# A change to a kernel

A Trainium2 kernel in raw Bass. Each change is traced through the code before it is run; then its result is given, and at the end why.

## The inputs

From the reference program:

~~~python
kernel_name = 'mk_prb_d1_jaxref_r8_12df89'
_drawn_inputs = setup_inputs
def setup_inputs(seed: int=0):
    np.random.seed(seed)
    _w = jnp.asarray
    def _L0_attn_setup():
        import jax, jax.numpy as jnp
        import numpy as np
        B, T, C = (64, 32, 128)
        N_HEAD, HEAD_SIZE, KV_RANK = (16, 64, 128)
        BLOCK_SIZE = 32
        key = jax.random.key(seed)
        ks = jax.random.split(key, 5)
        HD = N_HEAD * HEAD_SIZE
        def init(k, shape):
            fan_in = shape[0]
            bound = 1.0 / np.sqrt(fan_in)
            return jax.random.uniform(k, shape, jnp.float32, -bound, bound)
        return {'x': jax.random.normal(ks[0], (B, T, C), jnp.float32), 'w_kv_down': init(ks[1], (C, KV_RANK)), 'w_kv_up': init(ks[2], (KV_RANK, 2 * HD)), 'w_q': init(ks[3], (C, HD)), 'w_out': init(ks[4], (HD, C))}
    _L0_attn_in = _L0_attn_setup()
    def _L0_ffn_setup():
        import jax, jax.numpy as jnp
        import numpy as np
        B, T, D, E, H = (8, 256, 128, 8, 32)
        LN_EPS = 1e-05
        key = jax.random.key(seed)
        ks = jax.random.split(key, 4)
        return {'x': jax.random.normal(ks[0], (B, T, D), dtype=jnp.float32), 'Wg': jax.random.normal(ks[1], (E, D), dtype=jnp.float32) * 0.02, 'ln_scale': jnp.ones((E, D), dtype=jnp.float32), 'ln_bias': jnp.zeros((E, D), dtype=jnp.float32), 'W1': jax.random.normal(ks[2], (E, D, H), dtype=jnp.float32) * 0.02, 'b1': jnp.zeros((E, H), dtype=jnp.float32), 'W2': jax.random.normal(ks[3], (E, H, D), dtype=jnp.float32) * 0.02, 'b2': jnp.zeros((E, D), dtype=jnp.float32)}
    _L0_ffn_in = _L0_ffn_setup()
    _d = {'L0_attn_x': _L0_attn_in['x'], 'L0_attn_w_kv_down': _L0_attn_in['w_kv_down'], 'L0_attn_w_kv_up': _L0_attn_in['w_kv_up'], 'L0_attn_w_q': _L0_attn_in['w_q'], 'L0_attn_w_out': _L0_attn_in['w_out'], 'L0_ffn_Wg': _L0_ffn_in['Wg'], 'L0_ffn_ln_scale': _L0_ffn_in['ln_scale'], 'L0_ffn_ln_bias': _L0_ffn_in['ln_bias'], 'L0_ffn_W1': _L0_ffn_in['W1'], 'L0_ffn_b1': _L0_ffn_in['b1'], 'L0_ffn_W2': _L0_ffn_in['W2'], 'L0_ffn_b2': _L0_ffn_in['b2']}
    _x0 = _d['L0_attn_x']
    _d['L0_attn_x'] = jax.random.normal(jax.random.fold_in(jax.random.key(seed), 1), (4, 512, 128), dtype=_x0.dtype)
    del _x0
    return _d
def setup_inputs(seed=0):
    import zlib
    import numpy as np
    out = dict(_drawn_inputs(seed))
    spreads = {'L0_ffn_ln_scale': (1.0, 0.6),
     'L0_ffn_ln_bias': (0.0, 0.8),
     'L0_ffn_b1': (0.0, 0.8),
     'L0_ffn_b2': (0.0, 0.1)}
    factors = {'L0_attn_w_q': 8.0, 'L0_ffn_W1': 4.001, 'L0_ffn_W2': 3.646}
    for name, (base, spread) in spreads.items():
        noise = np.random.default_rng([zlib.crc32(name.encode()), seed]).standard_normal(out[name].shape)
        drawn = base * np.exp(spread * noise) if base else spread * noise
        out[name] = jnp.asarray(drawn.astype(out[name].dtype))
    for name, factor in factors.items():
        out[name] = (out[name] * factor).astype(out[name].dtype)
    return out
~~~

## The kernel

This version passes the check below.

~~~python
import concourse.bass as bass
from concourse import mybir
from contextlib import ExitStack
F32 = mybir.dt.float32
F32R = mybir.dt.float32r
BF16 = mybir.dt.bfloat16
ALU = mybir.AluOpType
ACT = mybir.ActivationFunctionType
P = 128
NEG = -1.0e30
LN_EPS = 1e-5
def attention_and_experts(nc, x, w_kv_down, w_kv_up, w_q, w_out, wg, ln_scale, ln_bias, w1, b1, w2, b2, out):
    B, T, C = x.shape
    HD = w_q.shape[1]
    E, _, HID = w1.shape
    DH = 64
    PAIRS = HD // P
    TT = T // P
    NT = B * TT
    TOK = B * T
    G = E * HID // P
    EG = E // G
    UNITS = PAIRS * B
    SCALE = float(DH) ** -0.5
    assert C == P and T == 512 and w_kv_down.shape[1] == P and B == 4
    with ExitStack() as ctx:
        def sb(name, shape, dt=F32):
            return ctx.enter_context(nc.sbuf_tensor(name, shape, dt))
        def bank(name):
            return ctx.enter_context(nc.psum_tensor(name, [P, 512], F32))
        def sem(name):
            return ctx.enter_context(nc.semaphore(name))
        yT = sb("yT", [P, PAIRS, TOK])
        xn = yT[:, 7, :].rearrange("p (t c) -> p t c", c=C)
        xhat = yT[:, 6, :].rearrange("p (t c) -> p t c", c=C)
        xnT = yT[:, 5, :]
        xhatT = yT[:, 4, :]
        kv_up = yT[:, 3, :]
        wq_raw = yT[:, 2, 0:HD]
        w1_sb, w1s, w1b = (yT[:, 2, HD + n * E * HID:HD + (n + 1) * E * HID].rearrange("p (e h) -> p e h", e=E)
                           for n in range(3))
        x_sb = yT[:, 1, :].rearrange("p (t c) -> p t c", c=C)
        mask_new = yT[0:E, 0, :]
        wd, wdT = yT[:, 2, TOK - 2 * P:TOK - P], yT[:, 2, TOK - P:TOK]
        xh = sb("xh", [P, TOK], F32R)
        xl = sb("xl", [P, TOK], F32R)
        w_all = sb("w_all", [P, PAIRS, 6, P], F32R)
        w_qk = sb("w_qk", [P, 4, P], F32R)
        w_v = sb("w_v", [P, 2, P], F32R)
        gT = sb("gT", [P, G, TOK])
        mask_kept = nc.dram_tensor("mask_kept", [E, TOK], F32).ap()
        w2_sb = sb("w2_sb", [P, G, C])
        b2_sb = sb("b2_sb", [E, C])
        rows8 = sb("rows8", [E, 3, C])
        cols8 = sb("cols8", [P, 3, E])
        b1_rows = sb("b1_rows", [G, P])
        bias_h = sb("bias_h", [P, G])
        ident = sb("ident", [P, P])
        identb = sb("identb", [P, P], BF16)
        neg_kq = sb("neg_kq", [P, P], BF16)
        neg_qk = sb("neg_qk", [P, 512])
        ones = sb("ones", [P, DH])
        ones_r = sb("ones_r", [P, P], F32R)
        expand = sb("expand", [E, E * HID])
        order = sb("order", [P, E])
        stats = sb("stats", [P, NT, 6])
        mv = sb("mv", [P, NT, 2])
        nrm = sb("nrm", [P, 4, NT])
        logit = sb("logit", [P, NT, E])
        pick = sb("pick", [P, NT, E])
        best = sb("best", [P, 2, NT])
        QS = [[sb(f"QS{i}{h}", [P, 512], F32R) for h in range(2)] for i in range(2)]
        KD = [[sb(f"KD{i}{h}", [P, 512], F32R) for h in range(2)] for i in range(2)]
        KL = [[sb(f"KL{i}{h}", [P, 512], F32R) for h in range(2)] for i in range(2)]
        QM = [[sb(f"QM{i}{h}", [P, 512], F32R) for h in range(2)] for i in range(2)]
        PR = [[sb(f"PR{i}{h}", [P, 1280]) for h in range(2)] for i in range(2)]
        PS = [[sb(f"PS{i}{h}", [P, 384]) for h in range(2)] for i in range(2)]
        VS = [sb(f"VS{i}", [P, 512]) for i in range(4)]
        DG = [sb(f"DG{h}", [P, TT, P], F32R) for h in range(2)]
        mx = [sb(f"mx{h}", [P, TT]) for h in range(2)]
        scratch = sb("scratch", [P, 512])
        rden = sb("rden", [P, 512])
        wout_sb = PR[0][1][:, 0:PAIRS * C].rearrange("p (r c) -> p r c", c=C)
        x_again = [PR[0][0][:, 0:512], PR[0][0][:, 512:1024], VS[2][:], VS[0][:]]
        res = [VS[1], scratch]
        maskT = xl[0:E, :].bitcast(F32)
        st_a, st_b, st_c = bank("st_a"), bank("st_b"), bank("st_c")
        bd, be = bank("bd"), bank("be")
        bq, bk = bank("bq"), bank("bk")
        by = bank("by")
        d_x = [sem(f"d_x{b}") for b in range(B)]
        d_wd = sem("d_wd")
        d_kv = sem("d_kv")
        d_wq = sem("d_wq")
        d_small = sem("d_small")
        d_late = sem("d_late")
        d_mask = sem("d_mask")
        d_xa = [sem(f"d_xa{b}") for b in range(B)]
        d_wqk = sem("d_wqk")
        d_wv = sem("d_wv")
        d_out = [sem(f"d_out{i}") for i in range(2)]
        g_const = sem("g_const")
        g_step = sem("g_step")
        v_step = sem("v_step")
        p_wdT = sem("p_wdT")
        v_wdT = sem("v_wdT")
        p_fold = sem("p_fold")
        a_fold = sem("a_fold")
        v_fold = sem("v_fold")
        v_var = sem("v_var")
        a_std = sem("a_std")
        v_xn = sem("v_xn")
        p_xnT = sem("p_xnT")
        a_xnT = sem("a_xnT")
        v_xnT = sem("v_xnT")
        v_xhat = sem("v_xhat")
        p_xhatT = sem("p_xhatT")
        v_xhatT = sem("v_xhatT")
        p_rows = sem("p_rows")
        v_cols = sem("v_cols")
        p_bias = sem("p_bias")
        v_bias = sem("v_bias")
        p_logit = sem("p_logit")
        v_mask = sem("v_mask")
        p_hid = sem("p_hid")
        a_hid = sem("a_hid")
        p_maskT = sem("p_maskT")
        v_maskT = sem("v_maskT")
        p_exp = sem("p_exp")
        v_gm = sem("v_gm")
        s_q, s_k, s_v = sem("s_q"), sem("s_k"), sem("s_v")
        a_q, a_k, a_v = sem("a_q"), sem("a_k"), sem("a_v")
        v_q, v_k = sem("v_q"), sem("v_k")
        s_x, v_x = sem("s_x"), sem("v_x")
        v_turn = sem("v_turn")
        g_d, s_m, a_m = sem("g_d"), sem("s_m"), sem("a_m")
        s_st, a_e = sem("s_st"), sem("a_e")
        g_s1 = sem("g_s1")
        g_s = sem("g_s")
        s_y, s_l = sem("s_y"), sem("s_l")
        v_r, v_n = sem("v_r"), sem("v_n")
        s_o, v_o = sem("s_o"), sem("v_o")
        x_v = x.rearrange("b (j p) c -> p (b j) c", p=P)
        out_v = out.rearrange("b (j p) c -> p (b j) c", p=P)
        block = ctx.enter_context(nc.Block())
        tbank = [st_a, st_b, st_c, by]
        mbank = [bd, be, bq, bk]
        @block.sync
        def _(sp):
            sp.dma_start(wd, w_kv_down).then_inc(d_wd, 16)
            for b in range(B):
                sp.dma_start(x_sb[:, b * TT:(b + 1) * TT, :], x_v[:, b * TT:(b + 1) * TT, :]).then_inc(d_x[b], 16)
            sp.dma_start(kv_up, w_kv_up).then_inc(d_kv, 16)
            sp.dma_start(wq_raw, w_q).then_inc(d_wq, 16)
            sp.dma_start(rows8[:, 0, :], wg).then_inc(d_small, 16)
            sp.dma_start(rows8[:, 1, :], ln_scale).then_inc(d_small, 16)
            sp.dma_start(rows8[:, 2, :], ln_bias).then_inc(d_small, 16)
            sp.dma_start(b1_rows[:], b1.rearrange("(g e) h -> g (e h)", g=G)).then_inc(d_small, 16)
            sp.dma_start(w1_sb, w1.rearrange("e d h -> d e h")).then_inc(d_small, 16)
            sp.dma_start(w2_sb[:], w2.rearrange("(g e) h c -> (e h) g c", g=G)).then_inc(d_late, 16)
            sp.dma_start(b2_sb[:], b2).then_inc(d_late, 16)
            sp.wait_ge(v_maskT, B)
            sp.dma_start(mask_kept, mask_new).then_inc(d_mask, 16)
            sp.wait_ge(a_fold, 5)
            sp.wait_ge(v_fold, 5)
            sp.dma_start(w_qk[:].bitcast(F32), w_all[:, 0, 0:4, :].bitcast(F32)).then_inc(d_wqk, 16)
            sp.dma_start(w_v[:].bitcast(F32), w_all[:, 0, 4:6, :].bitcast(F32)).then_inc(d_wv, 16)
            sp.wait_ge(d_mask, 16)
            with sp.Fori(1, PAIRS) as p:
                sp.wait_ge(s_k, B * p)
                sp.dma_start(w_qk[:].bitcast(F32), w_all[:, p, 0:4, :].bitcast(F32)).then_inc(d_wqk, 16)
                sp.wait_ge(s_v, B * p)
                sp.dma_start(w_v[:].bitcast(F32), w_all[:, p, 4:6, :].bitcast(F32)).then_inc(d_wv, 16)
            sp.wait_ge(s_l, UNITS - 1)
            sp.dma_start(wout_sb, w_out.rearrange("(r p) c -> p r c", p=P)).then_inc(d_late, 16)
            sp.dma_start(maskT, mask_kept).then_inc(d_late, 16)
            for b in range(B):
                sp.dma_start(x_again[b].rearrange("p (t c) -> p t c", c=C), x_v[:, b * TT:(b + 1) * TT, :]).then_inc(d_xa[b], 16)
            for b in range(B):
                sp.wait_ge(v_o, b + 1)
                sp.dma_start(out_v[:, b * TT:(b + 1) * TT, :],
                             res[b % 2][:].rearrange("p (t c) -> p t c", c=C)).then_inc(d_out[b % 2], 16)
            for i in range(2):
                sp.wait_ge(d_out[i], 16 * B // 2)
        @block.gpsimd
        def _(pool):
            done = [0]
            def ordered(ins):
                done[0] += 1
                ins.then_inc(g_step, 1)
                pool.wait_ge(g_step, done[0])
            ordered(nc.gpsimd.memset(ident[:], 0.0))
            nc.gpsimd.affine_select(out=ident[:], in_=ident[:], compare_op=ALU.not_equal, fill=1.0, base=0,
                                    pattern=[[-1, P]], channel_multiplier=1).then_inc(g_const, 1)
            ordered(nc.gpsimd.memset(identb[:], 0.0))
            nc.gpsimd.affine_select(out=identb[:], in_=identb[:], compare_op=ALU.not_equal, fill=1.0, base=0,
                                    pattern=[[-1, P]], channel_multiplier=1).then_inc(g_const, 1)
            ordered(nc.gpsimd.memset(neg_kq[:], 0.0))
            nc.gpsimd.affine_select(out=neg_kq[:], in_=neg_kq[:], compare_op=ALU.is_ge, fill=NEG, base=0,
                                    pattern=[[1, P]], channel_multiplier=-1).then_inc(g_const, 1)
            ordered(nc.gpsimd.memset(neg_qk[:], 0.0))
            nc.gpsimd.affine_select(out=neg_qk[:, 384:512], in_=neg_qk[:, 384:512], compare_op=ALU.is_ge,
                                    fill=NEG, base=0, pattern=[[-1, P]], channel_multiplier=1).then_inc(g_const, 1)
            ordered(nc.gpsimd.memset(expand[:], 0.0))
            nc.gpsimd.affine_select(out=expand[:].rearrange("e (f h) -> e f h", f=E),
                                    in_=expand[:].rearrange("e (f h) -> e f h", f=E),
                                    compare_op=ALU.not_equal, fill=1.0, base=0,
                                    pattern=[[-1, E], [0, HID]], channel_multiplier=1).then_inc(g_const, 1)
            nc.gpsimd.memset(ones[:], 1.0)
            nc.gpsimd.memset(ones_r[:].bitcast(F32), 1.0)
            for e in range(E):
                last = nc.gpsimd.memset(order[:, e:e + 1], float(E - e))
            ordered(last)
            for i in range(2):
                ordered(nc.gpsimd.memset(KL[i][0][DH:P, :].bitcast(F32), -1.0 / DH))
                last = nc.gpsimd.memset(KL[i][1][0:DH, :].bitcast(F32), -1.0 / DH)
                if i == 0:
                    ordered(last)
            last.then_inc(g_const, 1)
            pool.wait_ge(g_const, 6)
            nsum = [0]
            def diagonal(u, h):
                pool.wait_ge(v_x, 3 * (2 * u + h + 1))
                nc.gpsimd.tensor_tensor(DG[h][:], ident[:].unsqueeze(1).to_broadcast([P, TT, P]),
                                        mx[h][:].unsqueeze(2).to_broadcast([P, TT, P]),
                                        ALU.mult).then_inc(g_d, 1)
            def sums(u, i, h):
                pr, ps = PR[i][h], PS[i][h]
                pool.wait_ge(a_e, 3 * (2 * u + h + 1))
                base = 2 * (2 * u + h)
                nc.gpsimd.tensor_tensor(ps[:, 0:384], pr[:, 128:512], pr[:, 512:896], ALU.add).then_inc(g_s1, 1)
                pool.wait_ge(g_s1, base + 1)
                nc.gpsimd.tensor_tensor(ps[:, 128:384], ps[:, 128:384], pr[:, 1024:1280], ALU.add).then_inc(g_s1, 1)
                pool.wait_ge(g_s1, base + 2)
                nc.gpsimd.tensor_tensor(ps[:, 256:384], ps[:, 256:384], pr[:, 896:1024], ALU.add).then_inc(g_s, 1)
            def step(u, i, first=False, last=False):
                if not first:
                    sums(u, i, 0)
                    sums(u, i, 1)
                if not last:
                    diagonal(u + 1, 0)
                    diagonal(u + 1, 1)
            step(-1, 1, first=True)
            for b in range(B):
                step(b, b % 2)
            with pool.Fori(1, PAIRS - 1) as p:
                for b in range(B):
                    step(B * p + b, b % 2)
            for b in range(B):
                step(B * (PAIRS - 1) + b, b % 2, last=b == B - 1)
        @block.scalar
        def _(act):
            for n in range(4):
                act.wait_ge(p_fold, n + 1)
                o = (2, 4)[n // 2]
                dst = w_all[:, 4 * (n % 2):4 * (n % 2) + 4, o, :]
                nc.scalar.activation(dst, mbank[n][:].rearrange("p (r c) -> p r c", c=P), ACT.Copy).then_inc(a_fold, 1)
            act.wait_ge(d_wq, 16)
            nc.scalar.activation(w_all[:, :, 0, :], wq_raw.rearrange("p (r c) -> p r c", c=P), ACT.Copy,
                                 scale=SCALE).then_inc(a_fold, 1)
            for k in range(2):
                act.wait_ge(v_var, k + 1)
                nc.scalar.activation(nrm[:, 1, :], nrm[:, 0, :], ACT.Sqrt).then_inc(a_std, 1)
                if k == 0:
                    for b in range(B):
                        act.wait_ge(p_xnT, b + 1)
                        nc.scalar.activation(xh[:, b * T:(b + 1) * T], tbank[b][:], ACT.Copy).then_inc(a_xnT, 1)
            act.wait_ge(v_bias, 1)
            for n in range(G * B):
                g, b = n // B, n % B
                act.wait_ge(p_hid, n + 1)
                nc.scalar.activation(gT[:, g, b * T:(b + 1) * T], mbank[n % 4][:], ACT.Gelu,
                                     bias=bias_h[:, g:g + 1]).then_inc(a_hid, 1)
            def high_parts(u, i):
                act.wait_ge(s_q, u + 1)
                nc.scalar.activation(QS[i][0][0:DH, :], bq[0:DH, :], ACT.Copy)
                nc.scalar.activation(QS[i][1][DH:P, :], bq[DH:P, :], ACT.Copy).then_inc(a_q, 1)
            def high_keys(u, i):
                act.wait_ge(s_k, u + 1)
                nc.scalar.activation(KD[i][0][0:DH, :], bk[0:DH, :], ACT.Copy)
                nc.scalar.activation(KD[i][0][DH:P, :], bk[0:DH, :], ACT.Copy)
                nc.scalar.activation(KD[i][1][0:DH, :], bk[DH:P, :], ACT.Copy)
                nc.scalar.activation(KD[i][1][DH:P, :], bk[DH:P, :], ACT.Copy).then_inc(a_k, 1)
            def values(u, s):
                act.wait_ge(s_v, u + 1)
                nc.scalar.activation(VS[s][:], by[:], ACT.Copy).then_inc(a_v, 1)
            def max_rows(u, i, h):
                act.wait_ge(s_m, 2 * u + h + 1)
                rows = slice(DH, P) if h == 0 else slice(0, DH)
                nc.scalar.activation(QM[i][h][rows, :], (be, bd)[h][rows, :], ACT.Copy).then_inc(a_m, 1)
            def exps(u, i, h):
                for n, (src, c0, w) in enumerate(((st_a, 0, 512), (st_b, 512, 512), (st_c, 1024, 256))):
                    act.wait_ge(s_st, 3 * (2 * u + h) + n + 1)
                    nc.scalar.activation(PR[i][h][:, c0:c0 + w], src[:, 0:w], ACT.Exp).then_inc(a_e, 1)
            def step(u, b, first=False, more=True, far=True):
                i = b % 2
                if not first:
                    exps(u, i, 0)
                if more:
                    values(u + 1, (b + 1) % 4)
                if not first:
                    exps(u, i, 1)
                if far:
                    high_parts(u + 2, i)
                if more:
                    max_rows(u + 1, 1 - i, 0)
                if far:
                    high_keys(u + 2, i)
                if more:
                    max_rows(u + 1, 1 - i, 1)
            high_parts(0, 0)
            high_keys(0, 0)
            step(-1, 3, first=True)
            for b in range(B):
                step(b, b)
            with act.Fori(1, PAIRS - 1) as p:
                for b in range(B):
                    step(B * p + b, b)
            for b in range(B):
                step(B * (PAIRS - 1) + b, b, more=b < B - 1, far=b < B - 2)
        @block.vector
        def _(dve):
            done = [0]
            def ordered(ins):
                done[0] += 1
                ins.then_inc(v_step, 1)
                dve.wait_ge(v_step, done[0])
            dve.wait_ge(g_const, 6)
            def layer_norm(k, src, dst, signal):
                for t in range(NT):
                    if k == 0 and t % TT == 0:
                        dve.wait_ge(d_x[t // TT], 16)
                    last = nc.vector.bn_stats(stats[:, t, :], src[:, t, :])
                ordered(last)
                for t in range(NT):
                    last = nc.vector.bn_aggr(mv[:, t, :], stats[:, t, :])
                ordered(last)
                var, r, t2 = nrm[:, 0, :], nrm[:, 2, :], nrm[:, 3, :]
                nc.vector.tensor_scalar(var, mv[:, :, 1], LN_EPS, None, ALU.add).then_inc(v_var, 1)
                dve.wait_ge(a_std, k + 1)
                ordered(nc.vector.reciprocal(r, nrm[:, 1, :]))
                ordered(nc.vector.tensor_tensor(t2, r, r, ALU.mult))
                ordered(nc.vector.tensor_tensor(t2, t2, var, ALU.mult))
                ordered(nc.vector.tensor_scalar(t2, t2, -0.5, 1.5, ALU.mult, ALU.add))
                ordered(nc.vector.tensor_tensor(r, r, t2, ALU.mult))
                for t in range(NT):
                    last = nc.vector.tensor_scalar(dst[:, t, :], src[:, t, :], mv[:, t, 0:1], nrm[:, 2, t:t + 1],
                                                   ALU.subtract, ALU.mult)
                    if t == NT - 1:
                        last.then_inc(signal, 1)
                dve.wait_ge(signal, 1)
            dve.wait_ge(p_wdT, 1)
            nc.vector.tensor_copy(wdT, by[:, 0:P]).then_inc(v_wdT, 1)
            layer_norm(0, x_sb, xn, v_xn)
            for n in range(4):
                dve.wait_ge(a_fold, n + 1)
                o = (2, 4)[n // 2]
                rs = slice(4 * (n % 2), 4 * (n % 2) + 4)
                nc.vector.tensor_tensor(w_all[:, rs, o + 1, :], mbank[n][:].rearrange("p (r c) -> p r c", c=P),
                                        w_all[:, rs, o, :].bitcast(F32), ALU.subtract).then_inc(v_fold, 1)
            dve.wait_ge(a_fold, 5)
            nc.vector.scalar_tensor_tensor(out=w_all[:, :, 1, :], in0=wq_raw.rearrange("p (r c) -> p r c", c=P),
                                           scalar=SCALE, in1=w_all[:, :, 0, :].bitcast(F32), op0=ALU.mult,
                                           op1=ALU.subtract).then_inc(v_fold, 1)
            for b in range(B):
                c = slice(b * T, (b + 1) * T)
                dve.wait_ge(a_xnT, b + 1)
                nc.vector.tensor_tensor(xl[:, c], tbank[b][:], xh[:, c].bitcast(F32), ALU.subtract)
                nc.vector.tensor_copy(xnT[:, c], tbank[b][:]).then_inc(v_xnT, 1)
            layer_norm(1, xn, xhat, v_xhat)
            dve.wait_ge(p_rows, 1)
            nc.vector.tensor_copy(cols8[:].rearrange("p a e -> p (a e)"), mbank[0][:, 0:3 * E]).then_inc(v_cols, 1)
            dve.wait_ge(v_cols, 1)
            dve.wait_ge(d_small, 16 * 5)
            nc.vector.tensor_tensor(w1s, w1_sb, cols8[:, 1, :].unsqueeze(2).to_broadcast([P, E, HID]), ALU.mult)
            nc.vector.tensor_tensor(w1b, w1_sb, cols8[:, 2, :].unsqueeze(2).to_broadcast([P, E, HID]),
                                    ALU.mult).then_inc(v_cols, 1)
            for b in range(B):
                dve.wait_ge(p_xhatT, b + 1)
                nc.vector.tensor_copy(xhatT[:, b * T:(b + 1) * T], tbank[b][:]).then_inc(v_xhatT, 1)
            dve.wait_ge(p_bias, 1)
            nc.vector.tensor_copy(bias_h[:], mbank[1][:, 0:G]).then_inc(v_bias, 1)
            dve.wait_ge(p_logit, 1)
            ordered(nc.vector.tensor_copy(logit[:].rearrange("p t e -> p (t e)"), mbank[2][:, 0:NT * E]))
            ordered(nc.vector.tensor_reduce(best[:, 0, :], logit[:], mybir.AxisListType.X, ALU.max))
            ordered(nc.vector.tensor_tensor(pick[:], logit[:], best[:, 0, :].unsqueeze(2).to_broadcast([P, NT, E]),
                                            ALU.is_ge))
            ordered(nc.vector.tensor_tensor(pick[:], pick[:], order[:].unsqueeze(1).to_broadcast([P, NT, E]),
                                            ALU.mult))
            ordered(nc.vector.tensor_reduce(best[:, 1, :], pick[:], mybir.AxisListType.X, ALU.max))
            nc.vector.tensor_tensor(pick[:], pick[:], best[:, 1, :].unsqueeze(2).to_broadcast([P, NT, E]),
                                    ALU.is_ge).then_inc(v_mask, 1)
            for b in range(B):
                dve.wait_ge(p_maskT, b + 1)
                nc.vector.tensor_copy(mask_new[:, b * T:(b + 1) * T], tbank[b][0:E, :]).then_inc(v_maskT, 1)
            for n in range(G * B):
                g, b = n // B, n % B
                dve.wait_ge(p_exp, n + 1)
                dve.wait_ge(a_hid, n + 1)
                c = gT[:, g, b * T:(b + 1) * T]
                nc.vector.tensor_tensor(c, tbank[n % 4][:], c, ALU.mult).then_inc(v_gm, 1)
            def low_parts(u, i):
                dve.wait_ge(a_q, u + 1)
                for h in range(2):
                    own = slice(0, DH) if h == 0 else slice(DH, P)
                    other = slice(DH, P) if h == 0 else slice(0, DH)
                    nc.vector.tensor_tensor(QS[i][h][other, :], bq[own, :], QS[i][h][own, :].bitcast(F32),
                                            ALU.subtract)
                    last = nc.vector.tensor_copy(QM[i][h][own, :], QS[i][h][own, :].bitcast(F32))
                last.then_inc(v_q, 1)
            def low_keys(u, i):
                dve.wait_ge(a_k, u + 1)
                for h in range(2):
                    own = slice(0, DH) if h == 0 else slice(DH, P)
                    last = nc.vector.tensor_tensor(KL[i][h][own, :], bk[own, :], KD[i][h][own, :].bitcast(F32),
                                                   ALU.subtract)
                last.then_inc(v_k, 1)
            def maxima(u, h):
                base = 3 * (2 * u + h)
                for n, parts in enumerate((((bd, 0, 3),), ((be, 0, 2), (be, 384, 0)), ((bd, 0, 1),))):
                    dve.wait_ge(s_x, base + n + 1)
                    dve.sem_inc(v_turn, 1)
                    for src, c0, j in parts:
                        w = P * (j + 1)
                        last = nc.vector.tensor_tensor_reduce(
                            out=src[:, c0:c0 + w], in0=src[:, c0:c0 + w], in1=neg_qk[:, 512 - w:512], scale=1.0,
                            scalar=-3.0e38, op0=ALU.add, op1=ALU.max, accum_out=mx[h][:, j:j + 1])
                    last.then_inc(v_x, 1)
            dve.wait_ge(d_mask, 16)
            def normalise(u, p, b):
                dve.wait_ge(s_l, u + 1)
                nc.vector.reciprocal(rden[:], bk[:]).then_inc(v_r, 1)
                dve.wait_ge(v_r, u + 1)
                dve.wait_ge(s_y, u + 1)
                nc.vector.tensor_tensor(yT[:, p, b * T:(b + 1) * T], by[:], rden[:], ALU.mult).then_inc(v_n, 1)
            def step(u, p, b, first=False, norm=True, more=True, far=True):
                i = b % 2
                if more:
                    maxima(u + 1, 0)
                    maxima(u + 1, 1)
                if norm:
                    normalise(u - 1, p if b else p - 1, (b - 1) % B)
                if far:
                    low_parts(u + 2, i)
                    low_keys(u + 2, i)
            low_parts(0, 0)
            low_keys(0, 0)
            step(-1, 0, 3, norm=False)
            for b in range(B):
                step(b, 0, b, norm=b > 0)
            with dve.Fori(1, PAIRS - 1) as p:
                for b in range(B):
                    step(B * p + b, p, b)
            for b in range(B):
                step(B * (PAIRS - 1) + b, PAIRS - 1, b, more=b < B - 1, far=b < B - 2)
            normalise(UNITS - 1, PAIRS - 1, B - 1)
            for b in range(B):
                dve.wait_ge(s_o, b + 1)
                if b >= 2:
                    dve.wait_ge(d_out[b % 2], 16)
                dve.wait_ge(d_xa[b], 16)
                nc.vector.tensor_tensor(res[b % 2][:], tbank[b][:], x_again[b], ALU.add).then_inc(v_o, 1)
        @block.tensor
        def _(pe):
            mm = nc.tensor.matmul
            pe.wait_ge(g_const, 6)
            pe.wait_ge(d_wd, 16)
            nc.tensor.transpose(by[:, 0:P], wd, ident[:]).then_inc(p_wdT, 1)
            pe.wait_ge(v_wdT, 1)
            pe.wait_ge(d_kv, 16)
            for n in range(4):
                mm(mbank[n][:], wdT, kv_up[:, n * 512:(n + 1) * 512], start=True, stop=True).then_inc(p_fold, 1)
            pe.wait_ge(v_xn, 1)
            for b in range(B):
                for j in range(TT):
                    last = nc.tensor.transpose(tbank[b][:, j * P:(j + 1) * P], xn[:, b * TT + j, :], ident[:])
                last.then_inc(p_xnT, 1)
            pe.wait_ge(v_fold, 4)
            pe.wait_ge(d_small, 16 * 5)
            for a in range(3):
                last = nc.tensor.transpose(mbank[0][:, a * E:(a + 1) * E], rows8[:, a, :], ident[0:E, 0:E])
            last.then_inc(p_rows, 1)
            pe.wait_ge(v_cols, 1)
            pe.wait_ge(v_xnT, B)
            for t in range(NT):
                last = mm(mbank[2][:, t * E:(t + 1) * E], xnT[:, t * P:(t + 1) * P], cols8[:, 0, :], start=True, stop=True)
            last.then_inc(p_logit, 1)
            pe.wait_ge(v_xhat, 1)
            for b in range(B):
                for j in range(TT):
                    last = nc.tensor.transpose(tbank[b][:, j * P:(j + 1) * P], xhat[:, b * TT + j, :], ident[:])
                last.then_inc(p_xhatT, 1)
            pe.wait_ge(v_cols, 2)
            for g in range(G):
                mm(mbank[1][:, g:g + 1], w1b.rearrange("p e h -> p (e h)")[:, g * P:(g + 1) * P],
                   ones[:, 0:1], start=True, stop=False)
                last = mm(mbank[1][:, g:g + 1], b1_rows[:], ident[0:G, g:g + 1], start=False, stop=True)
            last.then_inc(p_bias, 1)
            pe.wait_ge(v_bias, 1)
            pe.wait_ge(v_mask, 1)
            for n in range(G * B):
                g, b = n // B, n % B
                if g == 0:
                    pe.wait_ge(v_xhatT, b + 1)
                if n >= 4:
                    pe.wait_ge(a_hid, n - 3)
                mm(mbank[n % 4][:], w1s.rearrange("p e h -> p (e h)")[:, g * P:(g + 1) * P],
                   xhatT[:, b * T:(b + 1) * T], start=True, stop=True).then_inc(p_hid, 1)
            for b in range(B):
                for j in range(TT):
                    last = nc.tensor.transpose(tbank[b][0:E, j * P:(j + 1) * P], pick[:, b * TT + j, :], ident[:])
                last.then_inc(p_maskT, 1)
            for n in range(G * B):
                g, b = n // B, n % B
                if n < B:
                    pe.wait_ge(v_maskT, B)
                else:
                    pe.wait_ge(v_gm, n - 3)
                mm(tbank[n % 4][:], expand[:, g * P:(g + 1) * P], mask_new[:, b * T:(b + 1) * T],
                   start=True, stop=True).then_inc(p_exp, 1)
            pe.wait_ge(v_gm, G * B)
            pe.wait_ge(a_hid, G * B)
            def project_q(p, b):
                c = slice(b * T, (b + 1) * T)
                for n, (w, xx) in enumerate(((0, xh), (0, xl), (1, xh))):
                    last = mm(bq[:], w_qk[:, w, :], xx[:, c], start=n == 0, stop=n == 2)
                last.then_inc(s_q, 1)
            def project_k(p, b):
                c = slice(b * T, (b + 1) * T)
                for n, (w, xx) in enumerate(((2, xh), (2, xl), (3, xh))):
                    last = mm(bk[:], w_qk[:, w, :], xx[:, c], start=n == 0, stop=n == 2)
                last.then_inc(s_k, 1)
            def project_v(b):
                for j in range(TT):
                    c = slice(b * T + j * P, b * T + (j + 1) * P)
                    for n, (xx, w) in enumerate(((xh, 0), (xh, 1), (xl, 0))):
                        last = mm(by[:, j * P:(j + 1) * P], xx[:, c], w_v[:, w, :], start=n == 0, stop=n == 2)
                last.then_inc(s_v, 1)
            def score_piece(i, h, dst, parts):
                for c0, j in parts:
                    w = T - P * j
                    k = slice(j * P, (j + 1) * P)
                    mm(dst[:, c0:c0 + w], KD[i][h][:, k], QS[i][h][:, T - w:T], start=True, stop=False)
                    mm(dst[:, c0:c0 + w], KL[i][h][:, k], QM[i][h][:, T - w:T], start=False, stop=False)
                    last = mm(dst[:, c0:c0 + P], identb[:], neg_kq[:], start=False, stop=True)
                last.then_inc(s_st, 1)
            def all_scores(u, i, h):
                pe.wait_ge(a_m, 2 * u + h + 1)
                for n, (dst, parts) in enumerate(((st_a, ((0, 0),)), (st_b, ((0, 1), (384, 3))), (st_c, ((0, 2),)))):
                    s = 3 * (2 * u + h) + n - 2
                    if not isinstance(s, int) or s > 0:
                        pe.wait_ge(a_e, s)
                    score_piece(i, h, dst, parts)
            def max_piece(i, h, dst, parts):
                for c0, j in parts:
                    w = P * (j + 1)
                    last = mm(dst[:, c0:c0 + w], QS[i][h][:, j * P:(j + 1) * P], KD[i][h][:, 0:w], start=True, stop=True)
                last.then_inc(s_x, 1)
            def pv(b, j):
                i, s = b % 2, b % 4
                w = T - P * j
                c0 = (0, 512, 1024, 896)[j]
                for h in range(2):
                    last = mm(by[h * DH:(h + 1) * DH, P * j:T], VS[s][:, j * P + h * DH:j * P + (h + 1) * DH],
                              PR[i][h][:, c0:c0 + w], start=j == 0, stop=j == TT - 1)
                if j == TT - 1:
                    last.then_inc(s_y, 1)
            def denominators(b):
                i = b % 2
                for h in range(2):
                    mm(bk[h * DH:(h + 1) * DH, 0:P], ones[:], PR[i][h][:, 0:P], start=True, stop=True)
                    last = mm(bk[h * DH:(h + 1) * DH, P:T], ones[:], PS[i][h][:], start=True, stop=True)
                last.then_inc(s_l, 1)
            def spread_max(h):
                mm((be, bd)[h][:], ones_r[:], DG[h][:].rearrange("p t c -> p (t c)"), start=True, stop=True).then_inc(s_m, 1)
            def step(u, p, b, first=False, prev=True, more=True, far=True):
                i = b % 2
                nb, fb, pb = (b + 1) % B, (b + 2) % B, (b - 1) % B
                np_ = p if b < B - 1 else p + 1
                fp = p if b < B - 2 else p + 1
                if not first:
                    all_scores(u, i, 0)
                if more:
                    pe.wait_ge(d_wv, 16 * (np_ + 1))
                    if not first and (prev and not (isinstance(u, int) and u < 2)):
                        pe.wait_ge(v_n, u - 1)
                    project_v(nb)
                if not first:
                    all_scores(u, i, 1)
                if more:
                    pe.wait_ge(v_q, u + 2)
                    pe.wait_ge(v_k, u + 2)
                    if not first:
                        pe.wait_ge(a_m, 2 * u + 2)
                    max_piece(1 - i, 0, bd, ((0, 3),))
                    max_piece(1 - i, 0, be, ((0, 2), (384, 0)))
                if prev:
                    if more:
                        pe.wait_ge(a_v, u + 2)
                    else:
                        pe.wait_ge(v_n, u - 1)
                        pe.wait_ge(v_r, u - 1)
                    pe.wait_ge(a_e, 6 * u)
                    pv(pb, 0)
                if more:
                    pe.wait_ge(v_x, 6 * (u + 1) + 1)
                    max_piece(1 - i, 0, bd, ((0, 1),))
                if prev:
                    pv(pb, 1)
                if more:
                    pe.wait_ge(v_x, 6 * (u + 1) + 3)
                    max_piece(1 - i, 1, bd, ((0, 3),))
                    max_piece(1 - i, 1, be, ((0, 2), (384, 0)))
                if prev:
                    pv(pb, 2)
                    pv(pb, 3)
                if more:
                    pe.wait_ge(v_x, 6 * (u + 1) + 4)
                    max_piece(1 - i, 1, bd, ((0, 1),))
                if prev:
                    pe.wait_ge(g_s, 2 * u)
                    denominators(pb)
                if far:
                    pe.wait_ge(d_wqk, 16 * (fp + 1))
                    pe.wait_ge(v_q, u + 2)
                    project_q(fp, fb)
                if more:
                    pe.wait_ge(g_d, 2 * (u + 1) + 1)
                    pe.wait_ge(v_x, 6 * (u + 1) + 5)
                    spread_max(0)
                if far:
                    if prev:
                        pe.wait_ge(v_r, u)
                    project_k(fp, fb)
                if more:
                    pe.wait_ge(g_d, 2 * (u + 1) + 2)
                    pe.wait_ge(v_x, 6 * (u + 1) + 6)
                    spread_max(1)
            pe.wait_ge(d_wqk, 16)
            project_q(0, 0)
            project_k(0, 0)
            step(-1, -1, B - 1, first=True, prev=False)
            for b in range(B):
                step(b, 0, b, prev=b > 0)
            with pe.Fori(1, PAIRS - 1) as p:
                for b in range(B):
                    step(B * p + b, p, b)
            for b in range(B):
                step(B * (PAIRS - 1) + b, PAIRS - 1, b, more=b < B - 1, far=b < B - 2)
            pe.wait_ge(a_e, 6 * UNITS)
            pe.wait_ge(v_n, UNITS - 1)
            for j in range(TT):
                pv(B - 1, j)
            pe.wait_ge(g_s, 2 * UNITS)
            pe.wait_ge(v_r, UNITS - 1)
            denominators(B - 1)
            pe.wait_ge(d_late, 16 * 4)
            pe.wait_ge(v_n, UNITS)
            for b in range(B):
                for j in range(TT):
                    c = slice(b * T + j * P, b * T + (j + 1) * P)
                    dst = tbank[b][:, j * P:(j + 1) * P]
                    mm(dst, maskT[:, c], b2_sb[:], start=True, stop=False)
                    for g in range(G):
                        mm(dst, gT[:, g, c], w2_sb[:, g, :], start=False, stop=False)
                    for r in range(PAIRS):
                        last = mm(dst, yT[:, r, c], wout_sb[:, r, :], start=False, stop=r == PAIRS - 1)
                last.then_inc(s_o, 1)
_INS = ["L0_attn_x", "L0_attn_w_kv_down", "L0_attn_w_kv_up", "L0_attn_w_q", "L0_attn_w_out", "L0_ffn_Wg",
        "L0_ffn_ln_scale", "L0_ffn_ln_bias", "L0_ffn_W1", "L0_ffn_b1", "L0_ffn_W2", "L0_ffn_b2"]
def kernel(**inputs):
    import numpy as _np
    import concourse.bacc as _bacc
    from concourse import mybir as _mybir
    from concourse.bass_utils import run_bass_kernel_spmd as _run
    nc = _bacc.Bacc("TRN2", target_bir_lowering=False, num_devices=1)
    arrays, args = {}, []
    for name in _INS:
        a = _np.ascontiguousarray(inputs[name])
        arrays[f"in_{name}_dram"] = a
        args.append(nc.dram_tensor(f"in_{name}_dram", a.shape, _mybir.dt.from_np(a.dtype), kind="ExternalInput").ap())
    shape = inputs["L0_attn_x"].shape
    dt = _mybir.dt.from_np(_np.dtype("float32"))
    args.append(nc.dram_tensor("out_0_dram", shape, dt, kind="ExternalOutput").ap())
    attention_and_experts(nc, *args)
    r = _run(nc, [arrays], core_ids=[0])
    return r.results[0]["out_0_dram"]
~~~

## The check

Each version is built for the chip and then run in the instruction-level simulator with its race detector on. The run must end, and the outputs must be finite and agree with the reference within bounds. A version can fail by a data race, a semaphore race, a deadlock, NaN or inf, wrong values, a read of memory that it has not written, or a refusal by the build. The simulator fills memory that was never written with NaN and refuses most reads of bytes that still belong to an earlier tile. The race detector takes semaphore waits and drains, with what follows from them, as order. Queue order serves between TensorE's matmuls and transposes, except in the row-tile case below; on another engine it does not order a compute instruction's write after an earlier compute instruction's read, whatever the distance. It also counts as data races, when nothing orders them, two engines on one PSUM bank and 32-partition quadrant, reads included; two matmuls from different row tiles of one tiling mode into one bank and quadrant; and two Pool instructions in which different Q7 cores both read or both write the same 16 partitions, the cores being counted from each operand's start partition. A wait on an engine's compute instruction covers its earlier compute instructions. Most reads of SBUF or PSUM bytes last written under another tensor's name are refused, padding included.

## Change 1, to the kernel above

~~~diff
--- before.py
+++ after.py
@@ -69,10 +69,11 @@
         logit = sb("logit", [P, NT, E])
         pick = sb("pick", [P, NT, E])
         best = sb("best", [P, 2, NT])
-        QS = [[sb(f"QS{i}{h}", [P, 512], F32R) for h in range(2)] for i in range(2)]
+        QSM = [[sb(f"QSM{i}{h}", [P, 2, 512], F32R) for h in range(2)] for i in range(2)]
+        QS = [[q[:, 0, :] for q in row] for row in QSM]
+        QM = [[q[:, 1, :] for q in row] for row in QSM]
         KD = [[sb(f"KD{i}{h}", [P, 512], F32R) for h in range(2)] for i in range(2)]
         KL = [[sb(f"KL{i}{h}", [P, 512], F32R) for h in range(2)] for i in range(2)]
-        QM = [[sb(f"QM{i}{h}", [P, 512], F32R) for h in range(2)] for i in range(2)]
         PR = [[sb(f"PR{i}{h}", [P, 1280]) for h in range(2)] for i in range(2)]
         PS = [[sb(f"PS{i}{h}", [P, 384]) for h in range(2)] for i in range(2)]
         VS = [sb(f"VS{i}", [P, 512]) for i in range(4)]
@@ -138,7 +139,8 @@
         g_s1 = sem("g_s1")
         g_s = sem("g_s")
         s_y, s_l = sem("s_y"), sem("s_l")
-        v_r, v_n = sem("v_r"), sem("v_n")
+        a_r, v_r, v_r2 = sem("a_r"), sem("v_r"), sem("v_r2")
+        v_n = sem("v_n")
         s_o, v_o = sem("s_o"), sem("v_o")
         x_v = x.rearrange("b (j p) c -> p (b j) c", p=P)
         out_v = out.rearrange("b (j p) c -> p (b j) c", p=P)
@@ -172,6 +174,7 @@
                 sp.wait_ge(s_v, B * p)
                 sp.dma_start(w_v[:].bitcast(F32), w_all[:, p, 4:6, :].bitcast(F32)).then_inc(d_wv, 16)
             sp.wait_ge(s_l, UNITS - 1)
+            sp.wait_ge(s_y, UNITS - 1)
             sp.dma_start(wout_sb, w_out.rearrange("(r p) c -> p r c", p=P)).then_inc(d_late, 16)
             sp.dma_start(maskT, mask_kept).then_inc(d_late, 16)
             for b in range(B):
@@ -233,11 +236,11 @@
                 nc.gpsimd.tensor_tensor(ps[:, 128:384], ps[:, 128:384], pr[:, 1024:1280], ALU.add).then_inc(g_s1, 1)
                 pool.wait_ge(g_s1, base + 2)
                 nc.gpsimd.tensor_tensor(ps[:, 256:384], ps[:, 256:384], pr[:, 896:1024], ALU.add).then_inc(g_s, 1)
-            def step(u, i, first=False, last=False):
+            def step(u, i, first=False, more=True):
                 if not first:
                     sums(u, i, 0)
                     sums(u, i, 1)
-                if not last:
+                if more:
                     diagonal(u + 1, 0)
                     diagonal(u + 1, 1)
             step(-1, 1, first=True)
@@ -247,7 +250,7 @@
                 for b in range(B):
                     step(B * p + b, b % 2)
             for b in range(B):
-                step(B * (PAIRS - 1) + b, b % 2, last=b == B - 1)
+                step(B * (PAIRS - 1) + b, b % 2, more=b < B - 1)
         @block.scalar
         def _(act):
             for n in range(4):
@@ -273,8 +276,10 @@
                                      bias=bias_h[:, g:g + 1]).then_inc(a_hid, 1)
             def high_parts(u, i):
                 act.wait_ge(s_q, u + 1)
-                nc.scalar.activation(QS[i][0][0:DH, :], bq[0:DH, :], ACT.Copy)
-                nc.scalar.activation(QS[i][1][DH:P, :], bq[DH:P, :], ACT.Copy).then_inc(a_q, 1)
+                for h, own in enumerate((slice(0, DH), slice(DH, P))):
+                    last = nc.scalar.activation(QSM[i][h][own, :, :],
+                                                bq[own, :].unsqueeze(1).to_broadcast([DH, 2, 512]), ACT.Copy)
+                last.then_inc(a_q, 1)
             def high_keys(u, i):
                 act.wait_ge(s_k, u + 1)
                 nc.scalar.activation(KD[i][0][0:DH, :], bk[0:DH, :], ACT.Copy)
@@ -292,8 +297,17 @@
                 for n, (src, c0, w) in enumerate(((st_a, 0, 512), (st_b, 512, 512), (st_c, 1024, 256))):
                     act.wait_ge(s_st, 3 * (2 * u + h) + n + 1)
                     nc.scalar.activation(PR[i][h][:, c0:c0 + w], src[:, 0:w], ACT.Exp).then_inc(a_e, 1)
-            def step(u, b, first=False, more=True, far=True):
+            def reciprocal(u):
+                act.wait_ge(s_l, u + 1)
+                if not isinstance(u, int) or u > 0:
+                    act.wait_ge(v_r2, u)
+                nc.scalar.activation(rden[:], bk[:], ACT.Ln).then_inc(a_r, 1)
+                act.wait_ge(a_r, 2 * u + 1)
+                nc.scalar.activation(rden[:], rden[:], ACT.Exp, scale=-1.0).then_inc(a_r, 1)
+            def step(u, b, first=False, prev=True, more=True, far=True):
                 i = b % 2
+                if prev:
+                    reciprocal(u - 1)
                 if not first:
                     exps(u, i, 0)
                 if more:
@@ -302,22 +316,22 @@
                     exps(u, i, 1)
                 if far:
                     high_parts(u + 2, i)
+                    high_keys(u + 2, i)
                 if more:
                     max_rows(u + 1, 1 - i, 0)
-                if far:
-                    high_keys(u + 2, i)
-                if more:
                     max_rows(u + 1, 1 - i, 1)
+            nc.scalar.preload_act_table_set("natural_log_exp_and_others")
             high_parts(0, 0)
             high_keys(0, 0)
-            step(-1, 3, first=True)
-            for b in range(B):
-                step(b, b)
+            step(-1, 3, first=True, prev=False)
+            for b in range(B):
+                step(b, b, prev=b > 0)
             with act.Fori(1, PAIRS - 1) as p:
                 for b in range(B):
                     step(B * p + b, b)
             for b in range(B):
                 step(B * (PAIRS - 1) + b, b, more=b < B - 1, far=b < B - 2)
+            reciprocal(UNITS - 1)
         @block.vector
         def _(dve):
             done = [0]
@@ -404,9 +418,8 @@
                 for h in range(2):
                     own = slice(0, DH) if h == 0 else slice(DH, P)
                     other = slice(DH, P) if h == 0 else slice(0, DH)
-                    nc.vector.tensor_tensor(QS[i][h][other, :], bq[own, :], QS[i][h][own, :].bitcast(F32),
+                    last = nc.vector.tensor_tensor(QS[i][h][other, :], bq[own, :], QS[i][h][own, :].bitcast(F32),
                                             ALU.subtract)
-                    last = nc.vector.tensor_copy(QM[i][h][own, :], QS[i][h][own, :].bitcast(F32))
                 last.then_inc(v_q, 1)
             def low_keys(u, i):
                 dve.wait_ge(a_k, u + 1)
@@ -427,14 +440,23 @@
                             scalar=-3.0e38, op0=ALU.add, op1=ALU.max, accum_out=mx[h][:, j:j + 1])
                     last.then_inc(v_x, 1)
             dve.wait_ge(d_mask, 16)
+            def invert(u):
+                dve.wait_ge(a_r, 2 * u + 2)
+                if not isinstance(u, int) or u > 0:
+                    dve.wait_ge(v_n, u)
+                nc.vector.tensor_tensor(scratch[:], bk[:], rden[:], ALU.mult).then_inc(v_r, 1)
+                dve.wait_ge(v_r, u + 1)
+                nc.vector.scalar_tensor_tensor(out=scratch[:], in0=scratch[:], scalar=2.0, in1=rden[:],
+                                               op0=ALU.subtract, op1=ALU.mult).then_inc(v_r2, 1)
             def normalise(u, p, b):
-                dve.wait_ge(s_l, u + 1)
-                nc.vector.reciprocal(rden[:], bk[:]).then_inc(v_r, 1)
-                dve.wait_ge(v_r, u + 1)
+                dve.wait_ge(v_r2, u + 1)
                 dve.wait_ge(s_y, u + 1)
-                nc.vector.tensor_tensor(yT[:, p, b * T:(b + 1) * T], by[:], rden[:], ALU.mult).then_inc(v_n, 1)
+                nc.vector.scalar_tensor_tensor(out=yT[:, p, b * T:(b + 1) * T], in0=by[:], scalar=-1.0,
+                                               in1=scratch[:], op0=ALU.mult, op1=ALU.mult).then_inc(v_n, 1)
             def step(u, p, b, first=False, norm=True, more=True, far=True):
                 i = b % 2
+                if norm:
+                    invert(u - 1)
                 if more:
                     maxima(u + 1, 0)
                     maxima(u + 1, 1)
@@ -453,6 +475,7 @@
                     step(B * p + b, p, b)
             for b in range(B):
                 step(B * (PAIRS - 1) + b, PAIRS - 1, b, more=b < B - 1, far=b < B - 2)
+            invert(UNITS - 1)
             normalise(UNITS - 1, PAIRS - 1, B - 1)
             for b in range(B):
                 dve.wait_ge(s_o, b + 1)
@@ -578,11 +601,18 @@
                 nb, fb, pb = (b + 1) % B, (b + 2) % B, (b - 1) % B
                 np_ = p if b < B - 1 else p + 1
                 fp = p if b < B - 2 else p + 1
+                if prev:
+                    if far or more:
+                        pe.wait_ge(v_k, u + 2)
+                    else:
+                        pe.wait_ge(v_r, u - 1)
+                    pe.wait_ge(g_s, 2 * u)
+                    denominators(pb)
                 if not first:
                     all_scores(u, i, 0)
                 if more:
                     pe.wait_ge(d_wv, 16 * (np_ + 1))
-                    if not first and (prev and not (isinstance(u, int) and u < 2)):
+                    if prev and not (isinstance(u, int) and u < 2):
                         pe.wait_ge(v_n, u - 1)
                     project_v(nb)
                 if not first:
@@ -594,45 +624,39 @@
                         pe.wait_ge(a_m, 2 * u + 2)
                     max_piece(1 - i, 0, bd, ((0, 3),))
                     max_piece(1 - i, 0, be, ((0, 2), (384, 0)))
+                if far:
+                    pe.wait_ge(d_wqk, 16 * (fp + 1))
+                    pe.wait_ge(v_q, u + 2)
+                    project_q(fp, fb)
+                if more:
+                    pe.wait_ge(v_x, 6 * (u + 1) + 1)
+                    max_piece(1 - i, 0, bd, ((0, 1),))
+                if far:
+                    if prev:
+                        pe.wait_ge(v_r, u)
+                    project_k(fp, fb)
+                if more:
+                    pe.wait_ge(v_x, 6 * (u + 1) + 3)
+                    max_piece(1 - i, 1, bd, ((0, 3),))
+                    max_piece(1 - i, 1, be, ((0, 2), (384, 0)))
                 if prev:
                     if more:
                         pe.wait_ge(a_v, u + 2)
                     else:
                         pe.wait_ge(v_n, u - 1)
-                        pe.wait_ge(v_r, u - 1)
                     pe.wait_ge(a_e, 6 * u)
                     pv(pb, 0)
-                if more:
-                    pe.wait_ge(v_x, 6 * (u + 1) + 1)
-                    max_piece(1 - i, 0, bd, ((0, 1),))
-                if prev:
-                    pv(pb, 1)
-                if more:
-                    pe.wait_ge(v_x, 6 * (u + 1) + 3)
-                    max_piece(1 - i, 1, bd, ((0, 3),))
-                    max_piece(1 - i, 1, be, ((0, 2), (384, 0)))
-                if prev:
-                    pv(pb, 2)
-                    pv(pb, 3)
                 if more:
                     pe.wait_ge(v_x, 6 * (u + 1) + 4)
                     max_piece(1 - i, 1, bd, ((0, 1),))
                 if prev:
-                    pe.wait_ge(g_s, 2 * u)
-                    denominators(pb)
-                if far:
-                    pe.wait_ge(d_wqk, 16 * (fp + 1))
-                    pe.wait_ge(v_q, u + 2)
-                    project_q(fp, fb)
+                    pv(pb, 1)
+                    pv(pb, 2)
+                    pv(pb, 3)
                 if more:
                     pe.wait_ge(g_d, 2 * (u + 1) + 1)
                     pe.wait_ge(v_x, 6 * (u + 1) + 5)
                     spread_max(0)
-                if far:
-                    if prev:
-                        pe.wait_ge(v_r, u)
-                    project_k(fp, fb)
-                if more:
                     pe.wait_ge(g_d, 2 * (u + 1) + 2)
                     pe.wait_ge(v_x, 6 * (u + 1) + 6)
                     spread_max(1)
~~~

### Trace

1. The hunks, in order.
 - Buffers: QS and QM become views of `QSM` [P, 2, 512].
 - Semaphores: `a_r` and `v_r2` added; `v_r`, `v_n` kept.
 - SP: also waits `s_y` at UNITS-1 before the final loads.
 - Pool: `last` becomes `more`.
 - ACT `high_parts`: bq is broadcast into QS and QM own rows.
 - ACT: `reciprocal` added (bk to rden by Ln, then Exp), with a table preload; `high_keys` precedes both `max_rows`.
 - DVE: the QM copy goes; `invert` added (bk, rden, scratch); `normalise` reads by and scratch.
 - PE: `denominators` moves to the start of a step, and the order of project_q, project_k and pv changes.

2. Space and views. Each QSM is 4096 B per partition, the sum of one QS and one QM, so nothing grows. `QS[i][h][:, k]` slices an AP of row length 512, and dim 0 remains the partition. The activation output is [64, 2, 512] at partition 0 or 64, and its input repeats bq with step 0. That is 1024 elements, under the 4K PSUM limit that the Trainium skill gives for ScalarE. The output dtype stays F32R, so QM gets the same rounded value that the old copy carried.

3. Is every row of QM written before `all_scores` reads it? Own rows come from `high_parts(u)`, other rows from `max_rows(u)`. For u=0 these are the preamble and ACT step -1. PE waits `a_m` at 2u+h+1, and the ACT increment for that head follows both writes. A wait on ACT covers its earlier instructions, so losing the DVE copy leaves no gap. `v_q` now hangs on the second subtract, with the first covered before it.

4. Can `high_parts(u+2)` overwrite QSM[i] while unit u uses it? It waits `s_q` at u+3. PE step u issues `all_scores(u,0)` and `all_scores(u,1)` before `project_q(fp, fb)`. The max pieces of u ran in step u-1. DVE's reads in low_parts(u) lie behind `v_q`, which PE waited for. KD and KL have the same cover, since project_k also follows the scores. Closed.

5. Bank bk. At u=1, low_keys(2) runs in DVE step 0 and makes `v_k` 3. PE step 1 waits v_k at 3 and g_s at 2, then runs denominators(0). ACT reciprocal(0) waits s_l at 1 and reads bk; DVE invert(0) waits a_r at 2 and only then reads bk, giving v_r=1. project_k(3) in step 1 waits v_r at 1. PE, ACT and DVE therefore take bk in turn.
 At u=10: v_k 12, g_s 20, a_r 20, v_r 10, then project_k(12).
 At u=30: v_k 32 comes from low_keys(31), and denominators(29) follows.
 At u=31: the wait is `v_r` at 30, which is invert(29), itself behind a_r 60. Then denominators(30). The tail waits v_r at 31 before denominators(31).
 At u=0 and u=-1 there is no denominator; v_k at 2 and 1 precede project_k(2) and project_k(1).

6. Does the early denominator read finished data? `g_s` at 2u follows both heads' sums of unit u-1, and Pool waited for `a_e` 6u first. PR[:,0:P] and PS are ready. Rewriting PR for u+1 requires s_st of step u+1, later than denominators and pv of u-1 in PE order. Pool's own PR reads were covered by PE's g_s wait.

7. rden and scratch. Ln of unit u writes rden after `v_r2` reaches u, so invert(u-1) has finished reading it. Exp waits a_r at 2u+1 for Ln, and DVE waits 2u+2. Only ACT increments a_r. At the tail, u=31 gives 63 and 64.
 invert(u) writes scratch after v_n reaches u, meaning normalise(u-1) has read it. The in-place second operation waits v_r at u+1. normalise waits v_r2 at u+1. For u=0, no earlier reader exists.
 `res[1]` is scratch: its write waits s_o at 2, and PE waited v_n at 32 before any output matmul. This read-then-write is ordered by semaphore, not by the DVE queue.

8. Values. With r=exp(-ln d), the code makes scratch=(d*r-2)*r, the negative of the Newton result. normalise computes by*(-1)*scratch, so the sign cancels. The denominator is a sum of positive exponentials with a term near 1 and at most about 512 terms, so Ln gets an ordinary positive input. The Trainium skill gives exp a coarse error, up to 165 ULP measured, but the Newton step squares it away.

9. Operand legality. `scratch` and `rden` are two SBUF inputs of one DVE instruction, both from partition 0. The instructions reading bk or by have one PSUM tensor input. ACT reads PSUM and writes SBUF. The skill lists `natural_log_exp_and_others` with both functions and says Copy is in every set. Gelu is already issued before the preload. How the builder treats `preload_act_table_set` is not printed.

10. Bank by. Step u waits v_n at u-1 before project_v(u+1), which covers normalise(u-2). For u=1 that would be 0, so skipping it is harmless; u=2 does wait 1. ACT copies V, giving a_v u+2, before pv(u-1). Step 31 waits v_n 30 before pv(30). The tail waits 31, and output waits 32. Dropping `not first` is inert because the first step has prev=False.

11. Is there a cycle? Taking step u, all engines having finished u-1:
 - PE: denominators(u-1) needs only v_k and g_s of step u-1. It releases ACT reciprocal and then DVE invert.
 - ACT: exps(u,0) follows all_scores(u,0); values follows project_v; exps(u,1) follows.
 - PE: first max pieces, then project_q, releasing high_parts. DVE maxima give v_x 6(u+1)+1, then the third piece. project_k needs v_r u, already produced by invert at the start of DVE's step.
 - DVE finishes maxima before normalise, and PE's pv needs a_v, a_e and v_x only. Its s_y then releases normalise.
 - Pool finishes sums(u), then diagonals, and spread_max releases max_rows.
 High keys now precede `max_rows(0)`, and project_k precedes `spread_max(0)` too, so the orders agree. At step -1, project_q needs v_q 1 and project_k needs v_x 1, both available. No cycle appears.

12. Banks be and bd. The h=1 pieces wait v_x 6(u+1)+3, after head 0's three maxima. The last piece waits +4. spread_max(0) into be waits +5, spread_max(1) into bd waits +6. The next unit's pieces wait a_m 2u+2 for their own u, after ACT's copies. Moving pv between them touches only by.

13. Final loads. s_l 31 and s_y 31 cover denominators(30) and pv(30), hence PR[0], VS[2] and VS[0]. Unit 31 uses PR[1] and VS[3]. Without the s_y wait, pv(30) could still be reading, since denominators now come first; the new line covers precisely that. xl is last read by project_v(31) in step 30, before both.

14. Every traced count closes, including both ends. The riskiest new access is denominators overwriting bk at the start of a step, closed by `pe.wait_ge(v_k, u + 2)` and, at step 31, `pe.wait_ge(v_r, u - 1)`. The table preload call is the remaining unseen part. The forecast is that the version passes.

Verdict before the run: it passes the check (chance of passing: 88 in 100).

### Result

The version passed the check.

## Why change 1 passed

A near version failed with a data race:

~~~text
RaceCondition: Single-core race (core 0)
WRITE(PR01) without proper synchronization with prior op READ(PR01) which is PE instruction #2122, but this WRITE is only synchronized with PE instructions through #2120. The current op is SDMA packets on HWDGE queue of SP (qSPDynamicHW) engines 0,1,2,3,4,5,6,7,8,9,10,11,12,13,14,15 (#31 on engine 0).
Prior Instruction I-3228 :  PE Matmult out=[dt.float32@by_set+32768:[[512, 64], [1, 512]]] in=[dt.float32@PR01_set:[[1280, 128], [1, 512]], dt.float32@VS2_set+64:[[512, 128], [1, 64]]] start_tensor_calc=True stop_tensor_calc=False tile_size=(128, 64) tile_position=(0, 64) 
[cut]
~~~

From that version to this one (the hunks that bear on the fault; 14 others are left out):

~~~diff
--- before.py
+++ after.py
@@ -176,4 +175,5 @@
                 sp.dma_start(w_v[:].bitcast(F32), w_all[:, p, 4:6, :].bitcast(F32)).then_inc(d_wv, 16)
             sp.wait_ge(s_l, UNITS - 1)
+            sp.wait_ge(s_y, UNITS - 1)
             sp.dma_start(wout_sb, w_out.rearrange("(r p) c -> p r c", p=P)).then_inc(d_late, 16)
             sp.dma_start(maskT, mask_kept).then_inc(d_late, 16)
@@ -611,15 +602,6 @@
                 np_ = p if b < B - 1 else p + 1
                 fp = p if b < B - 2 else p + 1
-                if not first:
-                    all_scores(u, i, 0)
-                if more:
-                    pe.wait_ge(d_wv, 16 * (np_ + 1))
-                    if not first and (prev and not (isinstance(u, int) and u < 2)):
-                        pe.wait_ge(v_n, u - 1)
-                    project_v(nb)
-                if not first:
-                    all_scores(u, i, 1)
                 if prev:
-                    if more:
+                    if far or more:
                         pe.wait_ge(v_k, u + 2)
                     else:
@@ -627,4 +609,13 @@
                     pe.wait_ge(g_s, 2 * u)
                     denominators(pb)
+                if not first:
+                    all_scores(u, i, 0)
+                if more:
+                    pe.wait_ge(d_wv, 16 * (np_ + 1))
+                    if prev and not (isinstance(u, int) and u < 2):
+                        pe.wait_ge(v_n, u - 1)
+                    project_v(nb)
+                if not first:
+                    all_scores(u, i, 1)
                 if more:
                     pe.wait_ge(v_q, u + 2)
~~~

The riskiest spot is the final reuse of unit 30's buffers. `wout_sb` is a view of `PR[0][1]`, and SP loads `w_out` into it while PE may still be in the last units. In the original kernel `denominators(pb)` came after `pv(pb, 3)`, so `sp.wait_ge(s_l, UNITS - 1)` also covered pv(30): a wait on an engine's compute instruction covers its earlier compute instructions. Once denominators precede pv, s_l = 31 says nothing about pv(30). This version adds `sp.wait_ge(s_y, UNITS - 1)`, and s_y = 31 is raised by pv(30)'s last matmul.

The near version already had denominators before `pv(pb, 0)` but lacked that wait. Its message names a WRITE to PR01 by an SP DMA against PE's READ. The matmul reads PR01 at offset 0, width 512, with `VS2_set+64`: pv(30), j = 0, h = 1. The DMA was ordered only through PE #2120, and the read is #2122.

The deciding rule, semaphore order reaching only the signalled instruction and earlier ones, comes from the check's statement and the message. The other moved bank, bk, is held by `pe.wait_ge(v_k, u + 2)`, `pe.wait_ge(v_r, u)` and, at u = 31, `pe.wait_ge(v_r, u - 1)`.

The trace in hindsight. Step 13 decided it: it saw that s_l no longer covers pv(30) and named the added s_y wait.
Step 11 is false twice at u = 31. "needs only v_k and g_s": there `far or more` is false, so denominators(30) waits v_r at 30 and g_s at 62, as step 5 says for v_r. "PE's pv needs a_v, a_e and v_x only": there it waits v_n at 30 and a_e at 186. Neither makes a cycle, since invert(29) and normalise(29) belong to DVE step 30.
Step 9 left `preload_act_table_set` open; the pass settles that it builds and simulates. Its effect on a chip is not run.

To carry over. When matmuls are reordered on PE, recheck each other engine's wait whose semaphore covered an earlier reader only through the old order, above all a final DMA that reuses the buffers.
